# A change to a kernel

A Trainium2 kernel in raw Bass. Each change is traced through the code before it is run; then its result is given, and at the end why.

## The inputs

The reference program's inputs, by name, type and shape:

~~~text
x: float32 [16, 64, 256]
ctx_2048: float32 [16, 64, 256]
mask_BxS2_bk0: bool [16, 64]
L0_attn_Wq: float32 [256, 256]
L0_attn_Wk: float32 [256, 256]
L0_attn_Wv: float32 [256, 256]
L0_attn_Wo: float32 [256, 256]
L0_ffn_w_router: float32 [8, 256]
L0_ffn_wg: float32 [8, 640, 256]
L0_ffn_wu: float32 [8, 640, 256]
L0_ffn_wd: float32 [8, 256, 640]
L0_ffn_sg: float32 [2, 640, 256]
L0_ffn_su: float32 [2, 640, 256]
L0_ffn_sd: float32 [2, 256, 640]
L1_attn_Wq: float32 [256, 256]
L1_attn_Wk: float32 [256, 64]
L1_attn_Wv: float32 [256, 64]
L1_attn_Wo: float32 [256, 256]
L1_attn_lam: float32 [16]
L1_ffn_router_w: float32 [16, 256]
L1_ffn_expert_bias: float32 [16]
L1_ffn_gate_proj: float32 [16, 256, 224]
L1_ffn_up_proj: float32 [16, 256, 224]
L1_ffn_down_proj: float32 [16, 224, 256]
~~~

## The kernel

This version passes the check below. Parts that the changes do not touch are left out, as marked.

~~~python
from contextlib import ExitStack
import numpy as np
import concourse.bass as bass
from concourse import mybir
F32 = mybir.dt.float32
F32R = mybir.dt.float32r
BF16 = mybir.dt.bfloat16
U8 = mybir.dt.uint8
ALU = mybir.AluOpType
ACT = mybir.ActivationFunctionType
AX = mybir.AxisListType.X
P = 128
BATCH, SEQ, D = 16, 64, 256
TOKENS = BATCH * SEQ
TILES = TOKENS // P
C = D // P
B2 = P // SEQ
HEADS, HD = 16, 16
PAIRS = HEADS // 2
CH = HEADS // C
KV = 4
JP = 2
# ... lines 23 to 26 left out
SB, G4 = 4, 4
E0, SHARED0, I0, TOP0 = 8, 2, 640, 2
E1, I1, TOP1 = 16, 224, 4
# ... lines 30 to 32 left out
K_ID, K_COS, K_SIN0, K_SIN1, K_H16, K_B8, K_CAUSAL, K_TRI0, K_TRI1, K_ONE4, K_COS1 = (
    0, 128, 144, 160, 176, 184, 192, 256, 320, 576, 580)
K_ALL = 596
A_QK, A_V, A_O, A_R = 0, 512, 768, 1024
A_ALL = 1032
W_QK, W_V, W_O, W_R = 0, 320, 384, 640
W_ALL = 656
# ... lines 40 to 44 left out
        self.eng, self.sem, self.per_round = eng, sem, per_round
    def start(self, i, n=0):
        self.base, self.n = i * self.per_round, n
    def done(self, ins):
        ins.then_inc(self.sem, 1)
        self.n += 1
    def wait(self):
        self.eng.wait_ge(self.sem, self.base + self.n)
    def end(self):
        assert self.n == self.per_round, (self.n, self.per_round)
def bc(ap, axis, n):
    ap = ap.unsqueeze(axis)
    shape = list(ap.shape)
    shape[axis] = n
    return ap.broadcast_to(shape)
# ... lines 60 to 65 left out
        K = whole.enter_context(nc.sbuf_tensor("K", [P, K_ALL], F32))
        ps = whole.enter_context(nc.psum_tensor("ps", [P, 8, 512], F32))
# ... lines 68 to 98 left out
def attention0(nc, x, consts, w_attn, ctx_rows, ctx_cols, mask, X, xh, xl, K, ps, comb_dram):
    ctx = ExitStack()
    semaphores = []
    with ctx:
        def sb(name, shape, dt=F32):
            return ctx.enter_context(nc.sbuf_tensor("a_" + name, shape, dt))
        def slots(name, shape, dt=F32):
            return [sb(f"{name}{s}", shape, dt) for s in range(2)]
        def sem(name):
            semaphores.append(nc.alloc_semaphore("a_" + name))
            return semaphores[-1]
        W = sb("W", [P, C, A_ALL])
# ... lines 111 to 117 left out
        logits = sb("logits", [P, TILES, E0])
# ... lines 119 to 130 left out
        xt = slots("xt", [P, D])
        xn = slots("xn", [P, D])
        xT = slots("xT", [P, C, P])
        rot = slots("rot", [P, 512])
        qk = slots("qk", [P, 512])
# ... lines 136 to 141 left out
        PT = slots("PT", [P, PAIRS, P])
        aT = slots("aT", [P, C, P])
# ... lines 144 to 149 left out
        loaded = sem("loaded")
        ctx_loaded = [sem(f"ctx_loaded{s}") for s in range(2)]
        set_up = sem("set_up")
        bufs_set = sem("bufs_set")
# ... lines 154 to 169 left out
        kT_turned = sem("kT_turned")
# ... lines 171 to 173 left out
        shifted = sem("shifted")
# ... lines 175 to 178 left out
        pT_ready = [sem(f"pT_ready{h}") for h in range(2)]
        pv_ready = sem("pv_ready")
        aT_ready = sem("aT_ready")
# ... lines 182 to 191 left out
        logits_kept = sem("logits_kept")
# ... lines 193 to 198 left out
        ident = K[:, K_ID:K_ID + P]
# ... lines 200 to 257 left out
            def apply_norm(i, s, k):
                t = i * 2 + s
                dve.wait_ge(rstd_ready, i * 6 + 2 * k + s + 1)
                nc.vector.tensor_scalar(xn[s][:], xt[s][:], mv[s][:, 0:1], rstd[s][:], ALU.subtract, ALU.mult).then_inc(xn_ready, 1)
# ... lines 262 to 291 left out
            def keep_pT(i, s):
                dve.wait_ge(pT_turned[1], i * 2 + s + 1)
                nc.vector.tensor_copy(PT[s][:, 4:8, :], ps[:, 4 * s + 3, :].rearrange("p (h q) -> p h q", h=4)).then_inc(pT_ready[1], 1)
            def add_attention(i, s):
                t = i * 2 + s
                dve.wait_ge(attn_ready, i * 2 + s + 1)
                step.done(nc.vector.tensor_tensor(xt[s][:], ps[:, 4 * s + 2, 0:D], X[:, t, :], ALU.add))
                step.wait()
# ... lines 300 to 319 left out
            def low_part(i, s):
                t = i * 2 + s
                dve.wait_ge(xh_ready, i * 2 + s + 1)
                nc.vector.tensor_tensor(xl[:, :, bass.ds(t * P, P)], xT[s][:], xh[:, :, bass.ds(t * P, P)].bitcast(F32),
                                        ALU.subtract).then_inc(low_ready, 1)
# ... lines 325 to 377 left out
            def keep_xT(i, s, k):
                act.wait_ge(xn_turned, i * 6 + 2 * k + s + 1)
                nc.scalar.copy(xT[s][:], ps[:, 4 * s, 0:D].rearrange("p (c t) -> p c t", c=C)).then_inc(xT_ready, 1)
# ... lines 381 to 387 left out
            def keep_qT(i, s):
                act.wait_ge(qT_turned, i * 2 + s + 1)
                nc.scalar.copy(qT[s][:], ps[:, 4 * s, 0:D].rearrange("p (c t) -> p c t", c=C)).then_inc(qT_ready, 1)
            def exps(i, s):
                act.wait_ge(shifted, i * 2 + s + 1)
                nc.scalar.activation(e[s][:], e[s][:], ACT.Exp, scale=float(HD) ** -0.5).then_inc(exp_ready, 1)
            def keep_pT(i, s):
                act.wait_ge(pT_turned[0], i * 2 + s + 1)
                nc.scalar.copy(PT[s][:, 0:4, :], ps[:, 4 * s, :].rearrange("p (h q) -> p h q", h=4)).then_inc(pT_ready[0], 1)
            def keep_aT(i, s):
                act.wait_ge(pv_ready, i * 2 + s + 1)
                nc.scalar.copy(aT[s][:], ps[:, 4 * s + 1, 0:D].rearrange("p (c t) -> p c t", c=C)).then_inc(aT_ready, 1)
# ... lines 400 to 405 left out
            def high_part(i, s):
                t = i * 2 + s
                act.wait_ge(xT_ready, i * 6 + 4 + s + 1)
                nc.scalar.copy(xh[:, :, bass.ds(t * P, P)], xT[s][:]).then_inc(xh_ready, 1)
            def keep_logits(i, s):
                t = i * 2 + s
                act.wait_ge(logits_ready, i * 2 + s + 1)
                nc.scalar.copy(logits[:, t, :], ps[:, 4 * s + 1, 0:E0]).then_inc(logits_kept, 1)
# ... lines 414 to 442 left out
            def turn_xn(i, s, k):
                pe.wait_ge(xn_ready, i * 6 + 2 * k + s + 1)
                for c in range(C):
                    mm = nc.tensor.transpose(ps[:, 4 * s, c * P:(c + 1) * P], xn[s][:, c * P:(c + 1) * P], ident)
                mm.then_inc(xn_turned, 1)
# ... lines 448 to 557 left out
def experts(nc, tag, w_dram, comb_dram, chunks, per_body, hidden, w_slots, h_slots, X, xh, xl, K, ps, out):
# ... lines 559 to 568 left out
        row, end, of = j * P, (j + 1) * P, []
# ... lines 570 to 577 left out
    with ctx:
        def sb(name, shape, dt=F32):
            return ctx.enter_context(nc.sbuf_tensor(f"{tag}_{name}", shape, dt))
        def sem(name):
            semaphores.append(nc.alloc_semaphore(f"{tag}_{name}"))
            return semaphores[-1]
# ... lines 584 to 614 left out
        ident = K[:, K_ID:K_ID + P]
# ... lines 616 to 738 left out
        def _(pe):
# ... lines 740 to 791 left out
            for t in range(TILES):
                if t >= 4:
                    pe.wait_ge(x_added, t - 3)
                for c in range(C):
                    part = oT[c][t // 4][:, (t % 4) * P:(t % 4 + 1) * P]
# ... lines 797 to 799 left out
def attention1(nc, w_attn, ctx_rows, ctx_lhs, lam, bias, X, xh, xl, K, ps, ctx_dram, comb_dram):
    ctx = ExitStack()
    semaphores = []
    UNITS = B2 * JP
# ... lines 804 to 806 left out
    QROWS, KROWS = 96, 96 + G4
    RING = 4
# ... lines 809 to 815 stand in the diff
    VS = 64 + 8
    assert sorted(M_TURN + G_TURN) == list(range(TURNS))
    with ctx:
        def sb(name, shape, dt=F32):
            return ctx.enter_context(nc.sbuf_tensor("b_" + name, shape, dt))
        def slots(name, shape, dt=F32):
            return [sb(f"{name}{s}", shape, dt) for s in range(2)]
        def sem(name):
            semaphores.append(nc.alloc_semaphore("b_" + name))
            return semaphores[-1]
        W = sb("W", [P, C, W_ALL])
# ... lines 827 to 832 left out
        logits = sb("logits", [P, TILES, E1])
# ... lines 834 to 844 left out
        xt = [sb(f"xt{n}", [P, D]) for n in range(3)]
        xn = [sb(f"xn{n}", [P, D]) for n in range(3)]
        xT = [sb(f"xT{n}", [P, C, P]) for n in range(3)]
        rot = slots("rot", [P, 320])
        qk = slots("qk", [P, 320])
# ... lines 850 to 857 left out
        PT = slots("PT", [P, UNITS, 2, P])
        aT = slots("aT", [P, C, P])
        craw = sb("craw", [P, TILES, D])
        cmp = craw[:].rearrange("p t d -> p (t d)")[:, 0:TILES * E1 * E1]
        chigh = sb("chigh", [P, TILES, D], F32R)
        clow = sb("clow", [P, TILES, D], F32R)
        Q = slots("Q", [KROWS, SB, D], F32R)
        Cx = slots("Cx", [KROWS, SB, G4, D], F32R)
# ... lines 866 to 869 left out
        ret = slots("ret", [P, 2, D])
        rden = sb("rden", [P, D])
        selr = sb("selr", [P, 2, 64])
# ... lines 873 to 878 stand in the diff
        pool_step = sem("pool_step")
# ... lines 880 to 889 left out
        kT_turned = sem("kT_turned")
# ... lines 891 to 893 left out
        shifted = sem("shifted")
# ... lines 895 to 901 left out
        pT_ready = [sem(f"pT_ready{h}") for h in range(2)]
        pv_ready = sem("pv_ready")
        aT_ready = sem("aT_ready")
        attn_ready = sem("attn_ready")
        ctx_loaded = [sem(f"ctx_loaded{s}") for s in range(2)]
        ctx_high = sem("ctx_high")
        ctx_low = sem("ctx_low")
# ... lines 909 to 921 left out
        ret_ready = sem("ret_ready")
# ... lines 923 to 926 left out
        logits_kept = sem("logits_kept")
# ... lines 928 to 935 left out
        block = ctx.enter_context(nc.Block())
# ... lines 937 to 942 stand in the diff
            return at(t - 1), at(t), at(t + 1), at(t + 2)
# ... lines 944 to 948 left out
        def _(sp):
            sp.dma_start(W[:], w_attn).then_inc(loaded, 16)
# ... lines 951 to 955 left out
            def place_ctx(t, s):
                for n, part in enumerate((0, 1, 0)):
                    for g in range(G4):
                        rows = slice(32 * n + 8 * g, 32 * n + 8 * g + 8)
                        src = ctx_dram[part, t].rearrange("(b g r) n -> g r b n", b=SB, g=G4)[g]
# ... lines 961 to 982 left out
        def _(pool):
            step = Steps(pool, pool_step, POOL_STEPS)
            nc.gpsimd.memset(half[:], -0.5)
            for s in range(2):
                nc.gpsimd.memset(Vbd[s][:], 0.0)
                nc.gpsimd.memset(VT[s][:], 0.0).then_inc(vt_cleared, 1)
                pool.wait_ge(vt_cleared, s + 1)
                nc.gpsimd.memset(VT[s][:, :, :, 32:40], 1.0)
                last = nc.gpsimd.memset(Cx[s][:].bitcast(F32), 0.0)
            last.then_inc(bufs_set, 1)
            pool.wait_ge(bufs_set, 1)
            def rsqrt(tile, k):
                t, s, _ = tile
                n = 2 if k == 2 else s
                pool.wait_ge(var_ready[k], t + 1)
                nc.gpsimd.tensor_tensor(rstd[n][:], veps[n][:], half[:, 0:1], ALU.pow).then_inc(rstd_ready[k], 1)
            def differences(tile, b):
                t, s, _ = tile
                u = slice(b * JP, (b + 1) * JP)
                pool.wait_ge(w_ready, t * B2 + b + 1)
# ... lines 1003 to 1006 left out
                nc.gpsimd.tensor_tensor(d[s][:, u].rearrange("p u g k -> p (u g) k"), e4[:, :, 0], e4[:, :, 1],
                                        ALU.subtract).then_inc(diff_ready, 1)
            def normalise_diff(tile, b):
                t, s, _ = tile
                u = slice(b * JP, (b + 1) * JP)
                pool.wait_ge(relu_ready, t * B2 + b + 1)
# ... lines 1013 to 1043 stand in the diff
            for t in range(2 * LOOP_END - 1, TILES + 1):
                advance(*around(t))
        @block.vector
        def _(dve):
# ... lines 1048 to 1067 stand in the diff
                nc.vector.tensor_copy(seen[n][:], stats[n][:])
                steps.done(nc.vector.bn_aggr(mv[n][:], stats[n][:]))
                steps.wait()
                nc.vector.tensor_scalar(veps[n][:], mv[n][:, 1:2], EPS, None, ALU.add).then_inc(var_ready[k], 1)
            def apply_norm(t, n, k):
                dve.wait_ge(rstd_ready[k], t + 1)
                nc.vector.tensor_scalar(xn[n][:], xt[n][:], mv[n][:, 0:1], rstd[n][:], ALU.subtract, ALU.mult).then_inc(xn_ready[k], 1)
            def take(tile):
                t, s, _ = tile
                a1_steps.start(t)
                a1_steps.done(nc.vector.tensor_copy(xt[s][:], X[:, t, :]))
                a1_steps.wait()
# ... lines 1080 to 1087 stand in the diff
                sin = bc(K[:, K_SIN1:K_SIN1 + HD], 1, HEADS + KV).rearrange("p h (e d) -> p h e d", e=2)
                r4 = rot[s][:].rearrange("p (h e d) -> p h e d", e=2, d=HD // 2)
                a1_steps.done(nc.vector.tensor_tensor(r4, q4[:, :, ::-1, :], sin, ALU.mult))
                a1_steps.wait()
                nc.vector.tensor_tensor(qk[s][:], qk[s][:], rot[s][:], ALU.add).then_inc(rope_ready, 1)
# ... lines 1093 to 1107 stand in the diff
                eu = e[s][:, u].rearrange("p g h k -> p (g h) k")
                nc.vector.tensor_tensor(eu, sc, bc(m, 2, SEQ), ALU.subtract).then_inc(shifted, 1)
                if u == UNITS - 1:
                    a1_steps.end()
            def weights(tile, b):
# ... lines 1113 to 1123 left out
            def diff_sums(tile, b):
                t, s, _ = tile
                dve.wait_ge(relu_ready, t * B2 + b + 1)
                ds = dsum[s][:, b * JP * KV:(b + 1) * JP * KV]
                a2_steps.done(nc.vector.tensor_reduce(ds, d[s][:, b * JP:(b + 1) * JP].rearrange("p u g k -> p (u g) k"), AX, ALU.add))
                a2_steps.wait()
                a2_steps.done(nc.vector.tensor_scalar(ds, ds, 1e-6, None, ALU.add))
                a2_steps.wait()
                nc.vector.reciprocal(ds, ds).then_inc(dsum_ready, 1)
# ... lines 1133 to 1143 stand in the diff
                a2_steps.end()
            def low_q(tile):
# ... lines 1146 to 1148 left out
                rows = Q[s][64:96].rearrange("p b m -> p (b m)")
                nc.vector.tensor_tensor(rows, spread, rows.bitcast(F32), ALU.subtract).then_inc(q_low, 1)
            def maxima(tile, n):
                t, s, _ = tile
                b, c, h = n // (2 * C), n // 2 % C, n % 2
                dve.wait_ge(s_ready, t * SU + n + 1)
                nc.vector.tensor_reduce(smax[s][:, b, c, 2 * h:2 * h + 2], ps[:, FIRST + n % 2, :].rearrange("p (g n) -> p g n", g=2),
                                        AX, ALU.max, negate=True).then_inc(s_max, 1)
            def add_cross(tile):
# ... lines 1158 to 1166 stand in the diff
                normalise(c_steps, t, 2, 2)
                c_steps.done(nc.vector.tensor_copy(X[:, t, :], xt[2][:]))
                c_steps.end()
            def low_part(tile):
                t, s, _ = tile
# ... lines 1172 to 1262 stand in the diff
            for t in range(2 * LOOP_END - 1, TILES + 1):
                advance(*around(t))
            dve.wait_ge(logits_kept, TILES)
# ... lines 1266 to 1284 left out
            for n in range(2):
                nc.vector.tensor_copy(combT[:, n * 512:(n + 1) * 512], ps[0:E1, n, :]).then_inc(combT_ready, 1)
        @block.scalar
        def _(act):
            def keep_xT(t, n, k, bank):
                act.wait_ge(xn_turned[k], t + 1)
                nc.scalar.copy(xT[n][:], ps[:, bank, 0:D].rearrange("p (c t) -> p c t", c=C)).then_inc(xT_ready[k], 1)
            def place_v(tile):
                t, s, _ = tile
# ... lines 1294 to 1307 stand in the diff
                t, s, _ = tile
                act.wait_ge(shifted, t * UNITS + (b + 1) * JP)
                eb = e[s][:, b * JP:(b + 1) * JP].rearrange("p u g h k -> p (u g h k)")
                nc.scalar.activation(eb, eb, ACT.Exp, scale=SC).then_inc(exp_ready, 1)
            def relu(tile, b):
                t, s, _ = tile
                act.wait_ge(diff_ready, t * B2 + b + 1)
                db = d[s][:, b * JP:(b + 1) * JP].rearrange("p u g k -> p (u g k)")
                nc.scalar.activation(db, db, ACT.Relu).then_inc(relu_ready, 1)
# ... lines 1317 to 1327 stand in the diff
                if not isinstance(t, int) or t >= 2:
                    act.wait_ge(pvx_done, (t - 1) * GT)
                nc.scalar.copy(VT[s][:, :, :, 0:8], vraw[s][:].rearrange("p c (b j d) -> p (c b) j d", j=G4, d=8)).then_inc(vt_ready, 1)
            def high_q(tile):
                t, s, _ = tile
                act.wait_ge(q_spread, t + 1)
                nc.scalar.copy(Q[s][0:QROWS].rearrange("p b m -> p (b m)"),
                               ps[0:QROWS, FIRST:FIRST + 2, :].rearrange("p u n -> p (u n)")).then_inc(q_high, 1)
            def keep_max(tile, b):
                t, s, _ = tile
                act.wait_ge(turn_filled, t * TURNS + M_TURN[b] + 1)
                nc.scalar.copy(Q[s][QROWS:KROWS, b], ps[QROWS:KROWS, RETS + M_TURN[b] % 2, 0:D]).then_inc(turn_read, 1)
# ... lines 1340 to 1346 left out
            def keep_ret(tile):
                t, s, _ = tile
                act.wait_ge(pvx_done, (t + 1) * GT)
                nc.scalar.copy(ret[s][:], ps[:, OUT, :].rearrange("p (k m) -> p k m", k=2)).then_inc(ret_ready, 1)
            def high_part(tile):
                t, s, _ = tile
                act.wait_ge(xT_ready[2], t + 1)
                nc.scalar.copy(xh[:, :, bass.ds(t * P, P)], xT[2][:]).then_inc(xh_ready, 1)
# ... lines 1355 to 1418 stand in the diff
            for t in range(2 * LOOP_END - 1, TILES + 1):
                advance(*around(t))
            act.wait_ge(l_shifted, 1)
            nc.scalar.activation(scores[:], logits[:], ACT.Exp).then_inc(l_exp, 1)
        @block.tensor
        def _(pe):
            def turn_xn(t, n, k, bank):
                pe.wait_ge(xn_ready[k], t + 1)
                for c in range(C):
                    mm = nc.tensor.transpose(ps[:, bank, c * P:(c + 1) * P], xn[n][:, c * P:(c + 1) * P], ident)
                mm.then_inc(xn_turned[k], 1)
            def project(tile):
# ... lines 1431 to 1437 stand in the diff
                    for h in range(2):
# ... lines 1439 to 1454 stand in the diff
                    pe.wait_ge(qT_ready, t + 1)
                    pe.wait_ge(k_placed, t + 1)
                elif u == 1:
                    pe.wait_ge(v_placed, t + 1)
# ... lines 1459 to 1465 stand in the diff
                                 Kbd[s][:, b].rearrange("p h k -> p (h k)"), start=False, stop=True).then_inc(scored, 1)
            def turn_probs(tile, b):
                t, s, _ = tile
# ... lines 1469 to 1475 stand in the diff
                for b in range(B2):
# ... lines 1477 to 1483 stand in the diff
            def project_out(tile):
# ... lines 1485 to 1491 stand in the diff
                t, s, _ = tile
                pe.wait_ge(xn_ready[1], t + 1)
                for b in range(SB):
                    dst = ps[0:QROWS, FIRST + b // 2, b % 2 * D:(b % 2 + 1) * D]
                    mm = nc.tensor.matmul(dst, sel[:, b].rearrange("p n r -> p (n r)"), xn[s][:], start=True, stop=True)
                mm.then_inc(q_spread, 1)
            def first_scores(tile, n):
# ... lines 1499 to 1504 left out
                elif n >= 2:
                    pe.wait_ge(s_max, t * SU + n - 1)
                nc.tensor.matmul(ps[:, FIRST + n % 2, :], Q[s][0:QROWS, b, c * P:(c + 1) * P],
                                 Cx[s][0:QROWS, b, 2 * h:2 * h + 2, :].rearrange("p g n -> p (g n)"),
                                 start=True, stop=True).then_inc(s_ready, 1)
# ... lines 1510 to 1516 stand in the diff
                                          start=True, stop=True, tile_position=(0, QROWS))
                mm.then_inc(turn_filled, 1)
            def second_scores(tile, g):
                t, s, _ = tile
                pe.wait_ge(turn_read, t * TURNS + (M_TURN[g // G4] + 1 if g == 0 else G_TURN[g] - 1))
# ... lines 1522 to 1525 left out
            def weigh_ctx(tile, g):
# ... lines 1527 to 1532 left out
                for c in range(C):
                    v = VT[s][:, c * SB + block_of].rearrange("p j x -> p (j x)")[:, j * 64:(j + 1) * 64]
# ... lines 1535 to 1579 stand in the diff
                        if j == G4 - 1 and g < GT - 1:
                            turn_max(now, block_of + 1)
                        second_scores(now, g)
                        if j < 2 and block_of + 1 < SB:
# ... lines 1584 to 1634 stand in the diff
            for t in range(2 * LOOP_END - 1, TILES + 1):
# ... lines 1636 to 1655 left out
    for at, n in ((K_TRI0, E0), (K_TRI1, E1)):
# ... lines 1657 to 1659 left out
def kernel(x, ctx_2048, mask_BxS2_bk0, L0_attn_Wq, L0_attn_Wk, L0_attn_Wv, L0_attn_Wo, L0_ffn_w_router, L0_ffn_wg,
# ... lines 1661 to 1665 left out
    def rows(w):
# ... lines 1667 to 1704 left out
~~~

## The check

Each version is built for the chip and then run in the instruction-level simulator with its race detector on. The run must end, and the outputs must be finite and agree with the reference within bounds. A version can fail by a data race, a semaphore race, a deadlock, NaN or inf, wrong values, a read of memory that it has not written, or a refusal by the build. The simulator fills memory that was never written with NaN and refuses most reads of bytes that still belong to an earlier tile.

## Change 1, to the kernel above

~~~diff
--- before.py
+++ after.py
@@ -809,7 +809,6 @@
     A1_STEPS, A2_STEPS, C_STEPS, POOL_STEPS = 8, 11, 6, 2
     SU = SB * C * 2
     FIRST, RETS, OUT = 3, 5, 7
-    CB = 2
     M_TURN = [0] + [5 * b - 1 for b in range(1, SB)]
     G_TURN = [g + 1 + (g + 1) // G4 - (g == GT - 1) for g in range(GT)]
     TURNS = GT + SB
@@ -873,6 +872,7 @@
         loaded = sem("loaded")
         set_up = sem("set_up")
         bufs_set = sem("bufs_set")
+        c1_cleared = sem("c1_cleared")
         a1_step = sem("a1_step")
         a2_step = sem("a2_step")
         c_step = sem("c_step")
@@ -937,6 +937,7 @@
         ident = K[:, K_ID:K_ID + P]
         PAIR_LOOP = TILES // 2
         LOOP_END = PAIR_LOOP - 1
+        TURNED, QK, V, QTURNED, KTURNED, UNIT, PROBS, WEIGHED, PROJECTED = 1, 2, 1, 0, 2, (2, 1, 0, 2), (1, 0), 2, 0
         def at(t):
             return (t, t % 2, t // 2) if 0 <= t < TILES else None
         def around(t):
@@ -1013,31 +1014,23 @@
                 pool.wait_ge(dsum_ready, t * B2 + b + 1)
                 db = d[s][:, u].rearrange("p u g k -> p (u g) k")
                 nc.gpsimd.tensor_tensor(db, db, bc(dsum[s][:, b * JP * KV:(b + 1) * JP * KV], 2, SEQ), ALU.mult).then_inc(probs_ready, 1)
-            def second_half(a, c):
-                step.start(a[0])
-                differences(a, 0)
-                if c is not None:
-                    rsqrt(c, 2)
-                differences(a, 1)
-                for b in range(B2):
-                    normalise_diff(a, b)
-                step.end()
-            def start_up():
-                rsqrt(at(0), 0)
-                second_half(at(0), None)
-                rsqrt(at(1), 0)
-                rsqrt(at(0), 1)
-            def advance(done, now, next1, next2):
-                if next1 is not None:
-                    second_half(next1, done)
-                elif done is not None:
+            def advance(done, now, attn, head):
+                if done is not None:
                     rsqrt(done, 2)
-                if next2 is not None:
-                    rsqrt(next2, 0)
-                if next1 is not None:
-                    rsqrt(next1, 1)
-            start_up()
-            advance(*around(0))
+                if attn is not None:
+                    step.start(attn[0])
+                    for b in range(B2):
+                        differences(attn, b)
+                if head is not None:
+                    rsqrt(head, 0)
+                if attn is not None:
+                    for b in range(B2):
+                        normalise_diff(attn, b)
+                    step.end()
+                    rsqrt(attn, 1)
+            rsqrt(at(0), 0)
+            for t in (-1, 0):
+                advance(*around(t))
             with pool.Fori(1, LOOP_END) as i:
                 advance(*odd_step(i))
                 advance(*even_step(i))
@@ -1048,20 +1041,12 @@
             a1_steps = Steps(dve, a1_step, A1_STEPS)
             a2_steps = Steps(dve, a2_step, A2_STEPS)
             c_steps = Steps(dve, c_step, C_STEPS)
-            dve.wait_ge(loaded, 64)
-            dve.wait_ge(bufs_set, 1)
+            nc.vector.memset(Cx[1][:].bitcast(F32), 0.0).then_inc(c1_cleared, 1)
             nc.vector.tensor_copy(idb[:], ident).then_inc(set_up, 1)
             nc.vector.tensor_copy(causal[:], K[:, K_CAUSAL:K_CAUSAL + SEQ]).then_inc(set_up, 1)
             nc.vector.tensor_copy(sel[:], bc(ident.rearrange("p (b r) -> p b r", b=SB), 2, 3)).then_inc(set_up, 1)
             nc.vector.tensor_copy(selr[:].rearrange("p q (h r) -> p q h r", h=2),
                                   ident.rearrange("p (h q r) -> p q h r", h=2, q=2)).then_inc(set_up, 1)
-            for s in range(2):
-                for b in range(SB):
-                    one = K[QROWS:KROWS, K_ONE4:K_ONE4 + G4]
-                    ins = nc.vector.tensor_copy(Cx[s][QROWS:KROWS, b], bc(one, 2, D))
-                ins.then_inc(bufs_set, 1)
-            dve.wait_ge(ctx_high, 1)
-            nc.vector.tensor_tensor(clow[:], craw[:], chigh[:].bitcast(F32), ALU.subtract).then_inc(ctx_low, 1)
             def normalise(steps, t, n, k):
                 steps.done(nc.vector.bn_stats(stats[n][:], xt[n][:]))
                 steps.wait()
@@ -1080,8 +1065,9 @@
                 normalise(a1_steps, t, s, 0)
             def rope(tile):
                 t, s, _ = tile
+                a1_steps.start(t, 3)
                 dve.wait_ge(qk_ready, t + 1)
-                src = ps[:, 1, 0:320]
+                src = ps[:, QK, 0:320]
                 nc.vector.tensor_tensor(qk[s][:].rearrange("p (h d) -> p h d", d=HD), src.rearrange("p (h d) -> p h d", d=HD),
                                         bc(K[:, K_COS1:K_COS1 + HD], 1, HEADS + KV), ALU.mult)
                 q4 = src.rearrange("p (h e d) -> p h e d", e=2, d=HD // 2)
@@ -1093,15 +1079,15 @@
             def place_k(tile):
                 t, s, _ = tile
                 dve.wait_ge(kT_turned, t + 1)
-                kT = ps[0:SEQ, 1, 0:P].rearrange("p (b k) -> p b k", b=B2)
+                kT = ps[0:SEQ, KTURNED, 0:P].rearrange("p (b k) -> p b k", b=B2)
                 nc.vector.tensor_tensor(Kbd[s][:], bc(kT, 2, BLK), bc(bc(K[0:SEQ, K_B8:K_B8 + BLK], 1, B2), 3, SEQ),
                                         ALU.mult).then_inc(k_placed, 1)
             def shift(tile, u):
                 t, s, _ = tile
-                if u == 2:
-                    a1_steps.start(t, A1_STEPS - 2)
+                if u == 0:
+                    a1_steps.start(t, A1_STEPS - UNITS)
                 dve.wait_ge(scored, t * UNITS + u + 1)
-                sc = ps[:, u % 3, :].rearrange("p (h k) -> p h k", k=SEQ)
+                sc = ps[:, UNIT[u], :].rearrange("p (h k) -> p h k", k=SEQ)
                 m = mx[s][:, u * BLK:(u + 1) * BLK]
                 a1_steps.done(nc.vector.tensor_reduce(m, sc, AX, ALU.max))
                 a1_steps.wait()
@@ -1133,11 +1119,11 @@
             def keep_pT(tile):
                 t, s, _ = tile
                 dve.wait_ge(pT_turned[1], t + 1)
-                nc.vector.tensor_copy(PT[s][:, 2:4].rearrange("p u g q -> p (u g q)"), ps[:, 0, :]).then_inc(pT_ready[1], 1)
+                nc.vector.tensor_copy(PT[s][:, 2:4].rearrange("p u g q -> p (u g q)"), ps[:, PROBS[1], :]).then_inc(pT_ready[1], 1)
             def add_attention(tile):
                 t, s, _ = tile
                 dve.wait_ge(attn_ready, t + 1)
-                a2_steps.done(nc.vector.tensor_tensor(xt[s][:], ps[:, 1, 0:D], xt[s][:], ALU.add))
+                a2_steps.done(nc.vector.tensor_tensor(xt[s][:], ps[:, PROJECTED, 0:D], xt[s][:], ALU.add))
                 a2_steps.wait()
                 normalise(a2_steps, t, s, 1)
                 nc.vector.tensor_copy(X[:, t, :], xt[s][:])
@@ -1158,9 +1144,9 @@
                 t, s, _ = tile
                 c_steps.start(t)
                 dve.wait_ge(ret_spread, t + 1)
-                c_steps.done(nc.vector.reciprocal(rden[:], ps[:, CB, D:2 * D]))
+                c_steps.done(nc.vector.reciprocal(rden[:], ps[:, OUT, D:2 * D]))
                 c_steps.wait()
-                c_steps.done(nc.vector.tensor_tensor(xt[2][:], ps[:, CB, 0:D], rden[:], ALU.mult))
+                c_steps.done(nc.vector.tensor_tensor(xt[2][:], ps[:, OUT, 0:D], rden[:], ALU.mult))
                 c_steps.wait()
                 c_steps.done(nc.vector.tensor_tensor(xt[2][:], xt[2][:], X[:, t, :], ALU.add))
                 c_steps.wait()
@@ -1172,91 +1158,76 @@
                 dve.wait_ge(xh_ready, t + 1)
                 nc.vector.tensor_tensor(xl[:, :, bass.ds(t * P, P)], xT[2][:], xh[:, :, bass.ds(t * P, P)].bitcast(F32),
                                         ALU.subtract).then_inc(low_ready, 1)
-            def first_half(a):
-                apply_norm(a[0], a[1], 0)
-                rope(a)
-                place_k(a)
-                for u in range(2):
-                    shift(a, u)
-            def start_up():
-                take(at(0))
-                first_half(at(0))
-                for u in range(2, UNITS):
-                    shift(at(0), u)
-                for b in range(B2):
-                    weights(at(0), b)
-                for b in range(B2):
-                    diff_sums(at(0), b)
-                keep_pT(at(0))
-                take(at(1))
-                add_attention(at(0))
-                apply_norm(0, 0, 1)
-                first_half(at(1))
-                low_q(at(0))
-                for n in range(2 * C):
-                    maxima(at(0), n)
-            def advance(done, now, next1, next2):
-                if next1 is not None:
-                    shift(next1, 2)
+            def first_norm(tile):
+                take(tile)
+                apply_norm(tile[0], tile[1], 0)
+            def advance(done, now, attn, head):
+                if done is not None:
+                    add_cross(done)
+                if now is not None:
+                    low_q(now)
+                if attn is not None:
+                    place_k(attn)
+                if done is not None:
+                    apply_norm(done[0], 2, 2)
+                if now is not None:
+                    for n in range(4):
+                        maxima(now, n)
+                if attn is not None:
+                    shift(attn, 0)
+                    shift(attn, 1)
+                if done is not None:
+                    low_part(done)
                 if now is not None:
                     for n in range(4, 6):
                         maxima(now, n)
-                if next1 is not None:
-                    shift(next1, 3)
-                    weights(next1, 0)
+                if attn is not None:
+                    shift(attn, 2)
+                    shift(attn, 3)
                 if now is not None:
                     for n in range(6, 8):
                         maxima(now, n)
-                if next1 is not None:
-                    weights(next1, 1)
-                if done is not None:
-                    add_cross(done)
-                    apply_norm(done[0], 2, 2)
-                if next1 is not None:
-                    diff_sums(next1, 0)
+                if attn is not None:
+                    weights(attn, 0)
                 if now is not None:
                     for n in range(8, 10):
                         maxima(now, n)
-                if next1 is not None:
-                    diff_sums(next1, 1)
+                if attn is not None:
+                    weights(attn, 1)
+                if head is not None:
+                    take(head)
                 if now is not None:
                     for n in range(10, 12):
                         maxima(now, n)
-                if done is not None:
-                    low_part(done)
-                if next1 is not None:
-                    keep_pT(next1)
-                if next2 is not None:
-                    take(next2)
+                if attn is not None:
+                    diff_sums(attn, 0)
+                if head is not None:
+                    apply_norm(head[0], head[1], 0)
+                if attn is not None:
+                    diff_sums(attn, 1)
                 if now is not None:
-                    for n in range(12, 14):
+                    for n in range(12, SU):
                         maxima(now, n)
-                if next1 is not None:
-                    add_attention(next1)
-                if next1 is not None:
-                    apply_norm(next1[0], next1[1], 1)
-                if next2 is not None:
-                    apply_norm(next2[0], next2[1], 0)
-                if now is not None:
-                    for n in range(14, SU):
-                        maxima(now, n)
-                if next1 is not None:
-                    low_q(next1)
-                if next2 is not None:
-                    rope(next2)
-                if next1 is not None:
-                    for n in range(2):
-                        maxima(next1, n)
-                if next2 is not None:
-                    place_k(next2)
-                if next1 is not None:
-                    for n in range(2, 4):
-                        maxima(next1, n)
-                if next2 is not None:
-                    for u in range(2):
-                        shift(next2, u)
-            start_up()
-            advance(*around(0))
+                if attn is not None:
+                    keep_pT(attn)
+                    add_attention(attn)
+                    apply_norm(attn[0], attn[1], 1)
+                if head is not None:
+                    rope(head)
+            first_norm(at(0))
+            dve.wait_ge(bufs_set, 1)
+            dve.wait_ge(c1_cleared, 1)
+            for s in range(2):
+                for b in range(SB):
+                    one = K[QROWS:KROWS, K_ONE4:K_ONE4 + G4]
+                    ins = nc.vector.tensor_copy(Cx[s][QROWS:KROWS, b], bc(one, 2, D))
+                ins.then_inc(bufs_set, 1)
+            dve.wait_ge(ctx_high, 1)
+            nc.vector.tensor_tensor(clow[:], craw[:], chigh[:].bitcast(F32), ALU.subtract).then_inc(ctx_low, 1)
+            dve.wait_ge(loaded, 64)
+            rope(at(0))
+            for t in (-1, 0):
+                advance(*around(t))
             with dve.Fori(1, LOOP_END) as i:
                 advance(*odd_step(i))
                 advance(*even_step(i))
@@ -1294,14 +1265,14 @@
                 act.wait_ge(v_ready, t + 1)
                 for h in range(2):
                     at = slice(h * SEQ, (h + 1) * SEQ)
-                    src = ps[at, 2, 0:B2 * 2 * HD].rearrange("p (b g d) -> p b g d", b=B2, g=2)
+                    src = ps[at, V, 0:B2 * 2 * HD].rearrange("p (b g d) -> p b g d", b=B2, g=2)
                     ins = nc.scalar.copy(Vbd[s][at, :, :, h * HD:(h + 1) * HD], src)
                 ins.then_inc(v_placed, 1)
             def keep_qT(tile):
                 t, s, _ = tile
                 act.wait_ge(qT_turned, t + 1)
                 for h in range(2):
-                    src = ps[h * SEQ:(h + 1) * SEQ, 0, 0:D].rearrange("p (j b q) -> p b j q", j=JP, b=B2)
+                    src = ps[h * SEQ:(h + 1) * SEQ, QTURNED, 0:D].rearrange("p (j b q) -> p b j q", j=JP, b=B2)
                     ins = nc.scalar.copy(qT[s][:, :, :, h, :], src)
                 ins.then_inc(qT_ready, 1)
             def exps(tile, b):
@@ -1317,11 +1288,11 @@
             def keep_pT(tile):
                 t, s, _ = tile
                 act.wait_ge(pT_turned[0], t + 1)
-                nc.scalar.copy(PT[s][:, 0:2].rearrange("p u g q -> p (u g q)"), ps[:, 1, :]).then_inc(pT_ready[0], 1)
+                nc.scalar.copy(PT[s][:, 0:2].rearrange("p u g q -> p (u g q)"), ps[:, PROBS[0], :]).then_inc(pT_ready[0], 1)
             def keep_aT(tile):
                 t, s, _ = tile
                 act.wait_ge(pv_ready, t + 1)
-                nc.scalar.copy(aT[s][:], ps[:, 2, 0:D].rearrange("p (c t) -> p c t", c=C)).then_inc(aT_ready, 1)
+                nc.scalar.copy(aT[s][:], ps[:, WEIGHED, 0:D].rearrange("p (c t) -> p c t", c=C)).then_inc(aT_ready, 1)
             def copy_v(tile):
                 t, s, use = tile
                 act.wait_ge(ctx_loaded[s], (use + 1) * 16)
@@ -1355,64 +1326,49 @@
             def keep_logits(tile):
                 t, s, _ = tile
                 act.wait_ge(logits_ready, t + 1)
-                nc.scalar.copy(logits[:, t, :], ps[:, CB, 0:E1]).then_inc(logits_kept, 1)
-            def first_half(a):
-                keep_xT(a[0], a[1], 0, 0)
-                place_v(a)
-                keep_qT(a)
-                copy_v(a)
-            def start_up():
-                first_half(at(0))
-                for b in range(B2):
-                    exps(at(0), b)
-                for b in range(B2):
-                    relu(at(0), b)
-                keep_pT(at(0))
-                keep_aT(at(0))
-                first_half(at(1))
-                high_q(at(0))
-                keep_max(at(0), 0)
-            def advance(done, now, next1, next2):
+                nc.scalar.copy(logits[:, t, :], ps[:, OUT, 0:E1]).then_inc(logits_kept, 1)
+            def advance(done, now, attn, head):
+                if now is not None:
+                    high_q(now)
+                if attn is not None:
+                    keep_qT(attn)
+                if done is not None:
+                    keep_xT(done[0], 2, 2, OUT)
+                    high_part(done)
+                    keep_logits(done)
+                if now is not None:
+                    keep_max(now, 0)
                 for g in range(GT):
                     if now is not None:
                         if g % G4 == G4 - 1 and g < GT - 1:
                             keep_max(now, (g + 1) // G4)
                         x_exp(now, g)
-                    if done is not None:
-                        if g == 6:
-                            keep_xT(done[0], 2, 2, CB)
-                            high_part(done)
-                        if g == 7:
-                            keep_logits(done)
-                    if next1 is not None:
-                        if g in (0, 2):
-                            exps(next1, g // 2)
-                        if g in (4, 5):
-                            relu(next1, g - 4)
-                        if g == 6:
-                            keep_pT(next1)
+                    if attn is not None:
+                        if g in (1, 3):
+                            exps(attn, g // 2)
+                        if g in (7, 8):
+                            relu(attn, g - 7)
                         if g == 9:
-                            keep_aT(next1)
-                        if g == 13:
-                            high_q(next1)
-                    if next2 is not None:
+                            keep_pT(attn)
                         if g == 11:
-                            keep_xT(next2[0], next2[1], 0, 0)
+                            keep_aT(attn)
+                    if head is not None:
                         if g == 12:
-                            place_v(next2)
+                            keep_xT(head[0], head[1], 0, TURNED)
                         if g == 14:
-                            keep_qT(next2)
+                            place_v(head)
                 if now is not None:
                     keep_ret(now)
-                if next1 is not None:
-                    keep_max(next1, 0)
-                if next2 is not None:
-                    copy_v(next2)
+                if head is not None:
+                    copy_v(head)
             act.wait_ge(craw_loaded, 16)
             nc.scalar.copy(chigh[:], craw[:]).then_inc(ctx_high, 1)
             act.wait_ge(bufs_set, 3)
-            start_up()
-            advance(*around(0))
+            keep_xT(0, 0, 0, TURNED)
+            place_v(at(0))
+            copy_v(at(0))
+            for t in (-1, 0):
+                advance(*around(t))
             with act.Fori(1, LOOP_END) as i:
                 advance(*odd_step(i))
                 advance(*even_step(i))
@@ -1431,7 +1387,7 @@
                 t, s, _ = tile
                 pe.wait_ge(xT_ready[0], t + 1)
                 for c in range(C):
-                    mm = nc.tensor.matmul(ps[:, 1, 0:320], xT[s][:, c, :], W[:, c, W_QK:W_QK + 320],
+                    mm = nc.tensor.matmul(ps[:, QK, 0:320], xT[s][:, c, :], W[:, c, W_QK:W_QK + 320],
                                           start=(c == 0), stop=(c == C - 1))
                 mm.then_inc(qk_ready, 1)
                 for b in range(B2):
@@ -1439,16 +1395,16 @@
                         rows = slice(h * SEQ, (h + 1) * SEQ)
                         for c in range(C):
                             wv = W[:, c, W_V:W_V + KV * HD].rearrange("p (n h d) -> p n h d", h=2, d=HD)[:, :, h, :]
-                            dst = ps[rows, 2, b * 2 * HD:(b + 1) * 2 * HD].rearrange("p (n d) -> p n d", d=HD)
+                            dst = ps[rows, V, b * 2 * HD:(b + 1) * 2 * HD].rearrange("p (n d) -> p n d", d=HD)
                             mm = nc.tensor.matmul(dst, xT[s][:, c, b * SEQ:(b + 1) * SEQ], wv, start=(c == 0), stop=(c == C - 1))
                 mm.then_inc(v_ready, 1)
             def turn_qk(tile):
                 t, s, _ = tile
                 pe.wait_ge(rope_ready, t + 1)
                 for j in range(JP):
-                    mm = nc.tensor.transpose(ps[:, 0, j * P:(j + 1) * P], qk[s][:, j * P:(j + 1) * P], ident)
+                    mm = nc.tensor.transpose(ps[:, QTURNED, j * P:(j + 1) * P], qk[s][:, j * P:(j + 1) * P], ident)
                 mm.then_inc(qT_turned, 1)
-                nc.tensor.transpose(ps[0:SEQ, 1, 0:P], qk[s][:, D:D + SEQ], ident).then_inc(kT_turned, 1)
+                nc.tensor.transpose(ps[0:SEQ, KTURNED, 0:P], qk[s][:, D:D + SEQ], ident).then_inc(kT_turned, 1)
             def score(tile, u):
                 t, s, _ = tile
                 if u == 0:
@@ -1459,7 +1415,7 @@
                 elif u == 3:
                     pe.wait_ge(shifted, t * UNITS + 1)
                 b, j = u // JP, u % JP
-                bank = ps[:, u % 3, :]
+                bank = ps[:, UNIT[u], :]
                 nc.tensor.matmul(bank.rearrange("p (h k) -> p h k", k=SEQ), idb[:], bc(causal[:], 1, BLK),
                                  start=True, stop=False)
                 nc.tensor.matmul(bank, qT[s][:, b, j].rearrange("p h q -> p (h q)"),
@@ -1469,7 +1425,7 @@
                 pe.wait_ge(probs_ready, t * B2 + b + 1)
                 for n in range(4):
                     part = d[s][:, b * JP + n // 2, 2 * (n % 2):2 * (n % 2) + 2].rearrange("p g k -> p (g k)")
-                    mm = nc.tensor.transpose(ps[:, 1 - b, n * P:(n + 1) * P], part, ident)
+                    mm = nc.tensor.transpose(ps[:, PROBS[b], n * P:(n + 1) * P], part, ident)
                 mm.then_inc(pT_turned[b], 1)
             def weigh_values(tile):
                 t, s, _ = tile
@@ -1477,7 +1433,7 @@
                     pe.wait_ge(pT_ready[b], t + 1)
                     for n in range(4):
                         j, g, r = n // 2, n % 2, 32 * n
-                        dst = ps[r:r + 32, 2, 0:D].rearrange("p (h b q) -> p b h q", h=2, b=B2)[:, b]
+                        dst = ps[r:r + 32, WEIGHED, 0:D].rearrange("p (h b q) -> p b h q", h=2, b=B2)[:, b]
                         mm = nc.tensor.matmul(dst, Vbd[s][:, b, g, :], PT[s][:, b * JP + j, g, :].rearrange("p (h q) -> p h q", h=2),
                                               start=True, stop=True, tile_position=(0, r))
                 mm.then_inc(pv_ready, 1)
@@ -1485,7 +1441,7 @@
                 t, s, _ = tile
                 pe.wait_ge(aT_ready, t + 1)
                 for c in range(C):
-                    mm = nc.tensor.matmul(ps[:, 1, 0:D], aT[s][:, c, :], W[:, c, W_O:W_O + D],
+                    mm = nc.tensor.matmul(ps[:, PROJECTED, 0:D], aT[s][:, c, :], W[:, c, W_O:W_O + D],
                                           start=(c == 0), stop=(c == C - 1))
                 mm.then_inc(attn_ready, 1)
             def spread_q(tile):
@@ -1510,7 +1466,7 @@
             def turn_max(tile, b):
                 t, s, _ = tile
                 pe.wait_ge(s_max, t * SU + (b + 1) * 2 * C)
-                if b > 0 or not (isinstance(t, int) and t == 0):
+                if b > 0:
                     pe.wait_ge(turn_read, t * TURNS + M_TURN[b] - 1)
                 for c in range(C):
                     mm = nc.tensor.matmul(ps[QROWS:KROWS, RETS + M_TURN[b] % 2, c * P:(c + 1) * P], smax[s][:, b, c, :], ident,
@@ -1535,45 +1491,41 @@
                     mm = nc.tensor.matmul(ps[r:r + 64, OUT, at:at + D], v, PX[g % RING][:, c, :], start=(j == 0 and c == 0),
                                           stop=(j == G4 - 1 and c == C - 1), tile_position=(0, r))
                 mm.then_inc(pvx_done, 1)
-            def spread_ret(tile, free):
+            def spread_ret(tile):
                 t, s, _ = tile
                 pe.wait_ge(ret_ready, t + 1)
-                if free is not None:
-                    pe.wait_ge(shifted, free)
                 for q in range(2):
                     for k in range(2):
-                        mm = nc.tensor.matmul(ps[64 * k:64 * k + 64, CB, q * D:(q + 1) * D], selr[:, q], ret[s][:, k],
+                        mm = nc.tensor.matmul(ps[64 * k:64 * k + 64, OUT, q * D:(q + 1) * D], selr[:, q], ret[s][:, k],
                                               start=True, stop=True, tile_position=(0, 64 * k))
                 mm.then_inc(ret_spread, 1)
             def route(tile):
                 t, s, _ = tile
                 pe.wait_ge(xT_ready[2], t + 1)
                 for c in range(C):
-                    mm = nc.tensor.matmul(ps[:, CB, 0:E1], xT[2][:, c, :], W[:, c, W_R:W_R + E1],
+                    mm = nc.tensor.matmul(ps[:, OUT, 0:E1], xT[2][:, c, :], W[:, c, W_R:W_R + E1],
                                           start=(c == 0), stop=(c == C - 1))
                 mm.then_inc(logits_ready, 1)
-            def second_half(a):
-                for u in range(2, UNITS):
-                    score(a, u)
-                for b in range(B2):
-                    turn_probs(a, b)
-                weigh_values(a)
-                project_out(a)
-            def first_half(a):
-                turn_xn(a[0], a[1], 0, 0)
-                project(a)
-                turn_qk(a)
-                for u in range(2):
-                    score(a, u)
-            def start_up():
-                first_half(at(0))
-                second_half(at(0))
-                first_half(at(1))
-                spread_q(at(0))
-                for n in range(2 * C):
-                    first_scores(at(0), n)
-                turn_max(at(0), 0)
-            def advance(done, now, next1, next2):
+            def advance(done, now, attn, head):
+                if done is not None:
+                    spread_ret(done)
+                if attn is not None:
+                    turn_qk(attn)
+                if now is not None:
+                    spread_q(now)
+                if done is not None:
+                    turn_xn(done[0], 2, 2, OUT)
+                if now is not None:
+                    for n in range(2 * C):
+                        first_scores(now, n)
+                if done is not None:
+                    route(done)
+                if attn is not None:
+                    score(attn, 0)
+                if now is not None:
+                    turn_max(now, 0)
+                if attn is not None:
+                    score(attn, 1)
                 for g in range(GT):
                     block_of, j = g // G4, g % G4
                     if now is not None:
@@ -1584,51 +1536,31 @@
                             for n in range(2):
                                 first_scores(now, 2 * C * (block_of + 1) + 2 * j + n)
                         if g == 2 and done is not None:
-                            pe.wait_ge(ret_ready, done[0] + 1)
+                            pe.wait_ge(logits_kept, done[0] + 1)
                         if g >= 2:
                             weigh_ctx(now, g - 2)
-                    if done is not None:
-                        if g == 3:
-                            spread_ret(done, None if next1 is None else next1[0] * UNITS + 3)
-                        if g == 6:
-                            turn_xn(done[0], 2, 2, CB)
-                        if g == 7:
-                            route(done)
-                    if next1 is not None:
-                        if g < 2:
-                            score(next1, 2 + g)
-                        if g in (6, 8):
-                            turn_probs(next1, g // 2 - 3)
-                        if g == 9:
-                            if done is not None:
-                                pe.wait_ge(logits_kept, done[0] + 1)
-                            weigh_values(next1)
-                        if g == 10:
-                            project_out(next1)
-                        if g == 13:
-                            spread_q(next1)
-                        if g >= 14:
-                            for n in range(2):
-                                first_scores(next1, 2 * (g - 14) + n)
-                    if next2 is not None:
+                    if attn is not None:
+                        if g in (1, 2):
+                            score(attn, g + 1)
+                        if g in (9, 10):
+                            turn_probs(attn, g - 9)
                         if g == 11:
-                            turn_xn(next2[0], next2[1], 0, 0)
-                        if g == 12:
-                            project(next2)
-                        if g == 14:
-                            turn_qk(next2)
+                            weigh_values(attn)
+                    if head is not None and g == 12:
+                        turn_xn(head[0], head[1], 0, TURNED)
+                    if attn is not None and g == 12:
+                        project_out(attn)
+                    if head is not None and g == 13:
+                        project(head)
                 if now is not None:
                     for g in range(GT - 2, GT):
                         weigh_ctx(now, g)
-                if next1 is not None:
-                    turn_max(next1, 0)
-                if next2 is not None:
-                    for u in range(2):
-                        score(next2, u)
             pe.wait_ge(loaded, 64)
             pe.wait_ge(set_up, 4)
-            start_up()
-            advance(*around(0))
+            turn_xn(0, 0, 0, TURNED)
+            project(at(0))
+            for t in (-1, 0):
+                advance(*around(t))
             with pe.Fori(1, LOOP_END) as i:
                 advance(*odd_step(i))
                 advance(*even_step(i))
~~~

### Trace

1. Hunks in order.
 - Constants: `CB = 2` goes.
 - New semaphore `c1_cleared`; new bank names `TURNED=1, QK=2, V=1, QTURNED=0, KTURNED=2, UNIT=(2,1,0,2), PROBS=(1,0), WEIGHED=2, PROJECTED=0`.
 - Pool: `second_half` and `start_up` fold into `advance(done, now, attn, head)`, called for t = -1 and 0, then the loop.
 - Vector start: the waits on `loaded` and `bufs_set` leave the top; a memset of `Cx[1]` is added; the `Cx` one-hot copies and `clow` move below `first_norm(at(0))`.
 - Vector: `rope` restarts its count at 3, `shift` at u == 0; reads move to the new banks; the order is rewritten.
 - Scalar: bank names, order, OUT in place of CB.
 - Tensor: bank names; `turn_max` loses its wait for b == 0; `spread_ret` loses `free`; order rewritten; the wait before `weigh_ctx` becomes `logits_kept`.

2. Step counts. `A1_STEPS` is 8. `take` does one copy plus two in `normalise`, so 3; `rope` starts at 3 and adds one, giving 4; `shift` starts at 8 - 4 = 4 and adds one reduce per unit, giving 8 at u == 3. `a1_steps.end()` holds. `c_steps` still counts reciprocal, mult, add, two in `normalise` and the copy: 6.

3. Early reads on the vector queue. `idb`, `causal` and `sel` now read `K` before any wait on `loaded`. `K` is a tensor of the whole kernel, passed to `attention0` first, where `ident = K[:, K_ID:K_ID + P]` is already used. The printed DMA of this phase loads `W`; the lines of the other loads are left out. Nothing printed makes `K` a late write, and `X` likewise comes from the earlier phase.

4. Does start-up wait in a circle? Vector runs `first_norm(at(0))`, which needs `rstd_ready[0]`. Pool gives it after its memsets and its own `pool.wait_ge(bufs_set, 1)`. Vector then waits `bufs_set >= 1` (pool) and `c1_cleared >= 1` (its own memset), and adds two, so `bufs_set` reaches 3. Scalar copies `chigh` after `craw_loaded`, with no need of `bufs_set`, then waits for 3. Vector's `ctx_high` wait is met. Tensor's `turn_xn(0, 0, 0, TURNED)` follows `set_up` 4 and `xn_ready[0]`. No circle.

5. Who writes `Cx[1]` at start? The added line on the vector queue is `nc.vector.memset(Cx[1][:].bitcast(F32), 0.0).then_inc(c1_cleared, 1)`, the first instruction of its block, with no wait before it. The pool block is
 `for s in range(2):` ... `last = nc.gpsimd.memset(Cx[s][:].bitcast(F32), 0.0)` and afterwards `last.then_inc(bufs_set, 1)`.
 Did the diff narrow that loop? The hunk at 937 adds one line (after the semaphore hunk balanced the dropped `CB`), and the next hunk header is `-1013 +1014`. The offset of +1 is unchanged, and no hunk lies between, so the pool lines stand as printed. For s = 0 pool clears `Cx[0]`; for s = 1 it clears `Cx[1]`, whole, all `KROWS` rows.

6. Does any wait order those two writes? Before pool's s = 1 memset, its printed waits are `pool.wait_ge(vt_cleared, s + 1)`, incremented by pool's own `VT` memsets. Pool never waits on `c1_cleared`; that name is waited on only in `dve.wait_ge(c1_cleared, 1)`. On the other side, vector's memset stands before `dve.wait_ge(bufs_set, 1)`. So vector may write while pool writes, in either order. The Trainium skill's architecture page says the engines are independent processors with their own streams, synchronising only through semaphores, and calls unsynchronised concurrent access a hazard. Both write 0.0, so values would agree, yet the detector looks at order, not value. The pair overlaps on every byte of `Cx[1]`.
 Could the shared SBUF port save it? The skill describes that as a port lock, not an ordering between instructions of two queues; and a 1-input or no-input vector op outside the 2-port modes does not even take it. This stays open: a write-write race on SBUF.

7. The later one-hot copies into `Cx[s][QROWS:KROWS]` wait for both `bufs_set` and `c1_cleared`, so they are ordered after both clears.

8. PSUM banks, middle trip with all four tiles. Bank 0: `turn_qk` follows `rope_ready`, which vector raises after `add_attention` read bank 0. `score` u = 2 reuses it after `qT_ready`, waited at u = 0. `turn_probs` b = 1 needs `probs_ready`, past all shifts of the block. `project_out` follows `pT_ready[1]` in `weigh_values`. Bank 1: `V` is drained by `place_v`, and u = 1 waits `v_placed`; `PROBS[0]` is drained before `weigh_values` ends its waits, ahead of `turn_xn` for head at g = 12; `project` waits `xT_ready[0]` before writing V there. Bank 2: QK is read before `rope_ready`, K turned is covered by `k_placed`, u = 3 by `shifted` + 1, and WEIGHED by `aT_ready` in `project_out`, which precedes `project(head)`. These close.

9. Bank 7. `spread_ret` waits `ret_ready`, the scalar read of OUT. `turn_xn(done, 2, 2, OUT)` waits `xn_ready[2]`, after vector's two reads. `route` waits `xT_ready[2]`, and `weigh_ctx` at g == 2 waits `logits_kept`. With `done` None, at t = 0, it is the first use in this phase. Closed.

10. `turn_max` at b == 0 no longer waits for `turn_read`. Bank 5 + 0 was last filled by turn 18 of the previous tile. Scalar reads the turns (`x_exp` is left out in part) before `keep_ret`, and `spread_ret(done)` has waited `ret_ready`; with scalar's strict FIFO this is covered as far as printed.

11. Weighing. The rescheduled banks and the start-up chain hold in the printed lines. What does not hold is the added vector clear of `Cx[1]` beside the pool loop that still clears both slots. It arises at the very start, with no semaphore path on any schedule, before any later effect could show. The forecast is a data race on `Cx[1]` reported between the vector and pool memsets.

Verdict before the run: it fails with a data race (chance of passing: 4 in 100).

### Result

The version failed with a data race.

~~~text
RaceCondition: Single-core race (core 0)
WRITE(b_Cx1) without proper synchronization with prior op WRITE(b_Cx1) which is DVE instruction #556, but this WRITE is only synchronized with DVE instructions through #555.
Prior Instruction I-3542 : DVE Memset out=[dt.float32@b_Cx1_set:[[4096, 100], [1, 4096]]] mode=Const constant=0  update:S[b_c1_cleared]++1
Current Instruction I-3389 :  PL Memset out=[dt.float32@b_Cx1_set:[[4096, 100], [1, 4096]]] mode=Const constant=0  update:S[b_bufs_set]++1
~~~

## Trying a fix

Steps 5 and 6 found this: DVE instruction #556, the `c1_cleared` memset, meets the PL memset incrementing `b_bufs_set` on all 100 rows of `b_Cx1`. Pool must clear only `Cx[0]`, and `bufs_set` must still vouch for both slots, since left-out loads likely wait on it.

~~~diff
--- before.py
+++ after.py
@@ -990,6 +990,6 @@
                 pool.wait_ge(vt_cleared, s + 1)
                 nc.gpsimd.memset(VT[s][:, :, :, 32:40], 1.0)
-                last = nc.gpsimd.memset(Cx[s][:].bitcast(F32), 0.0)
-            last.then_inc(bufs_set, 1)
+            pool.wait_ge(c1_cleared, 1)
+            nc.gpsimd.memset(Cx[0][:].bitcast(F32), 0.0).then_inc(bufs_set, 1)
             pool.wait_ge(bufs_set, 1)
             def rsqrt(tile, k):
~~~

Vector becomes the only one to clear `Cx[1]`. Pool takes `c1_cleared` before the memset that raises `bufs_set`, so a reader of that count is ordered after both clears. The vector memset waits for nothing printed, so no circle forms, and `bufs_set` still reaches 3. The remaining risk is a second fault in the new schedule or in a left-out wait of the sync queue; the printed order shows none. Chance of passing: 84 in 100.

The patched version passed the check.

The run confirms that the race is gone and no second fault showed; the patched version was not run on a chip. Leaving `Cx[1]` to vector cures the fault. `pool.wait_ge(c1_cleared, 1)` adds order that no printed line needs and gives up the overlap of the two clears. It rests on a guess about left-out loads. If a load needs it, the sync queue could wait instead.

## Why change 1 failed

The race detector asks for an order between two writes of the same bytes from different queues, and the message shows that it asks even where both write the constant 0. The Trainium skill's architecture page, which step 6 cites, calls unsynchronised concurrent access to the same memory a hazard. In the kernel before the change pool alone cleared both slots, and vector waited for `bufs_set` before it wrote there.

On a chip, likely only the checker objects: both writes store 0.0, and the printed one-hot copies follow both. The waits before the calls of `place_ctx` are left out. Not run.

The trace in hindsight. The forecast of the trace was right. Step 6 decided it, after step 5 showed from the hunk offsets that pool's loop over both slots was untouched; the message confirms the race. Step 3 rested on the left-out loads, since the other DMAs counted in `loaded` are not printed, and step 10 on `x_exp`, whose body is left out whole, not in part as that step has it. The patched version keeps the early reads of `K`, the new banks and the `turn_max` without its wait, so the simulator raised nothing against steps 3 and 8 to 10.

To carry over. When a change moves the clearing of one buffer slot to another engine, check that the old loop no longer writes that slot, or that a semaphore orders the two clears; equal values do not satisfy the race detector.
